# A change to a kernel

A Trainium2 kernel in Tile for eight cores. Each change is traced through the code before it is run; then its result is given, and at the end why.

## The inputs

From the reference program:

~~~python
kernel_name = 'mk_recurrent_d1_jaxref_r4_ee0288'
~~~

The reference program's inputs, by name, type and shape, before any split over the cores:

~~~text
L0_attn_x: bfloat16 [16, 512, 256]
L0_attn_norm_w: bfloat16 [256]
L0_attn_norm_b: bfloat16 [256]
L0_attn_in_proj_w: bfloat16 [1288, 256]
L0_attn_conv_w: bfloat16 [768, 4]
L0_attn_conv_b: bfloat16 [768]
L0_attn_dt_bias: bfloat16 [8]
L0_attn_A_log: bfloat16 [8]
L0_attn_D: bfloat16 [8]
L0_attn_rms_w: bfloat16 [512]
L0_attn_out_proj_w: bfloat16 [256, 512]
L0_ffn_tile_sigs: bfloat16 [8, 256]
L0_ffn_W: bfloat16 [8, 256, 256]
L0_ffn_b: bfloat16 [8, 256]
~~~

## The kernel

This version passes the check below.

~~~python
import contextlib
from concourse import mybir
import concourse.bass as bass
from concourse.libnrt import PhysicalAddress, get_dma_mask_from_physical, logical_to_physical_core_id
F32 = mybir.dt.float32
BF = mybir.dt.bfloat16
I32 = mybir.dt.int32
U32 = mybir.dt.uint32
AF = mybir.ActivationFunctionType
OP = mybir.AluOpType
AX = mybir.AxisListType
ET = mybir.EngineType
EPS = 1e-5
NT = 15
PIECES = ((0, 4), (4, 7), (7, 8))
def input_shard_spec():
    return {"L0_attn_x": (("core_a", "core_b", "hbm"), None, None)}
def kernel(tc, ins, outs):
    nc = tc.nc
    x, out = ins["L0_attn_x"], outs[0]
    V, S, G, P, Y = nc.vector, nc.scalar, nc.gpsimd, nc.tensor, nc.sync
    with contextlib.ExitStack() as es:
        cpool = es.enter_context(tc.sbuf_pool(name="consts", bufs=1))
        wk = es.enter_context(tc.sbuf_pool(name="work", bufs=2))
        pp = es.enter_context(tc.psum_pool(name="ps", bufs=1))
        dr = es.enter_context(tc.tile_pool(name="dr", bufs=1, space=bass.MemoryType.DRAM))
        man = es.enter_context(contextlib.ExitStack())
        man.enter_context(tc.manual_schedule(engines={ET.PE, ET.Activation, ET.Pool}))
        def C(shape, dt, name):
            return cpool.tile(shape, dt, name=name)
        NB = {"mm": 4, "la": 2, "st": 1, "o": 1}
        def PS(tag):
            return pp.tile([128, 512], F32, name=tag, tag=tag, bufs=NB[tag])
        X = C([128, 8, 256], BF, "X")
        for b in range(2):
            Y.dma_start(out=X[:, 4 * b:4 * b + 4, :], in_=x[b, :, :].rearrange("(t p) d -> p t d", p=128))
        ipw = ins["L0_attn_in_proj_w"]
        Wn = C([128, 10, 256], BF, "Wn")
        S.dma_start(out=Wn[:, 4:10, :], in_=ipw[512:1280, :].rearrange("(t p) d -> p t d", p=128))
        vr = C([14, 128], BF, "vr")
        cwn = C([6, 512], BF, "cwn")
        Wdn = C([8, 256], BF, "Wdn")
        Won = C([128, 2, 512], BF, "Won")
        S.dma_start(out=Wdn[:], in_=ipw[1280:1288, :])
        Y.dma_start(out=cwn[:], in_=ins["L0_attn_conv_w"][:, :].rearrange("(a p) k -> a (p k)", p=128))
        Y.dma_start(out=vr[0:2, :], in_=ins["L0_attn_norm_w"][:].rearrange("(a p) -> a p", p=128))
        Y.dma_start(out=vr[2:4, :], in_=ins["L0_attn_norm_b"][:].rearrange("(a p) -> a p", p=128))
        Y.dma_start(out=vr[4:10, :], in_=ins["L0_attn_conv_b"][:].rearrange("(a p) -> a p", p=128))
        Y.dma_start(out=vr[10:14, :], in_=ins["L0_attn_rms_w"][:].rearrange("(a p) -> a p", p=128))
        S.dma_start(out=Wn[:, 0:4, :], in_=ipw[0:512, :].rearrange("(t p) d -> p t d", p=128))
        S.dma_start(out=Won[:], in_=ins["L0_attn_out_proj_w"][:, :].rearrange("(t p) c -> p t c", p=128))
        fW = C([128, 16, 256], BF, "fW")
        Y.dma_start(out=fW[:], in_=ins["L0_ffn_W"][:, :, :].rearrange("e (k p) n -> p (e k) n", p=128))
        fb = C([1, 8, 256], BF, "fb")
        Y.dma_start(out=fb[:], in_=ins["L0_ffn_b"][:, :].rearrange("(o e) n -> o e n", o=1))
        idb = C([128, 128], BF, "idb")
        G.memset(idb[:], 1.0)
        G.affine_select(out=idb[:], in_=idb[:], compare_op=OP.is_equal, fill=0.0, base=0, pattern=[[-1, 128]], channel_multiplier=1)
        h8 = C([128, 3, 8], BF, "h8")
        sg = C([8, 256], BF, "sg")
        G.dma_start(out=sg[:], in_=ins["L0_ffn_tile_sigs"][:, :])
        G.dma_start(out=h8[:, 0, :], in_=ins["L0_attn_dt_bias"][:].partition_broadcast(128))
        G.dma_start(out=h8[:, 1, :], in_=ins["L0_attn_A_log"][:].partition_broadcast(128))
        G.dma_start(out=h8[:, 2, :], in_=ins["L0_attn_D"][:].partition_broadcast(128))
        onf = C([128, 128], F32, "onf")
        G.memset(onf[:], 1.0)
        onb = C([128, 128], BF, "onb")
        G.memset(onb[:], 1.0)
        zero = C([128, 256], BF, "zero")
        G.memset(zero[:], 0.0)
        U = C([128, 128], F32, "U")
        G.affine_select(out=U[:], in_=onf[:], compare_op=OP.is_ge, fill=0.0, base=0, pattern=[[1, 128]], channel_multiplier=-1)
        SL = C([128, 128], F32, "SL")
        G.affine_select(out=SL[:], in_=onf[:], compare_op=OP.is_gt, fill=0.0, base=0, pattern=[[-1, 128]], channel_multiplier=1)
        SLb = C([128, 128], BF, "SLb")
        G.affine_select(out=SLb[:], in_=onb[:], compare_op=OP.is_gt, fill=0.0, base=0, pattern=[[-1, 128]], channel_multiplier=1)
        SUb = C([128, 128], BF, "SUb")
        G.affine_select(out=SUb[:], in_=onb[:], compare_op=OP.is_gt, fill=0.0, base=0, pattern=[[1, 128]], channel_multiplier=-1)
        PRE = C([128, 12, 516], BF, "PRE")
        G.memset(PRE[:, :, 0:3], 0.0)
        thr = C([128, 8, 8], F32, "thr")
        G.iota(thr[:], pattern=[[0, 8], [128, 8]], base=0, channel_multiplier=0, allow_small_or_imprecise_dtypes=True)
        before = C([128, 8, 8], F32, "before")
        G.memset(before[:], 128.0)
        G.affine_select(out=before[:], in_=before[:], compare_op=OP.is_gt, fill=0.0, base=0, pattern=[[1, 8], [-1, 8]], channel_multiplier=0)
        slot = C([128, NT, 8], F32, "slot")
        G.iota(slot[:], pattern=[[128, NT], [0, 8]], base=0, channel_multiplier=0, allow_small_or_imprecise_dtypes=True)
        tie = C([128, 64], F32, "tie")
        G.iota(tie[:].rearrange("p (t e) -> p t e", e=8), pattern=[[0, 8], [-1, 8]], base=8, channel_multiplier=0, allow_small_or_imprecise_dtypes=True)
        eps = C([128, 1], F32, "eps")
        G.memset(eps[:], EPS)
        U8 = C([128, 128, 8], BF, "U8")
        G.affine_select(out=U8[:], in_=onb[:, 0:1].unsqueeze(2).to_broadcast([128, 128, 8]), compare_op=OP.is_ge, fill=0.0, base=0, pattern=[[1, 128], [0, 8]], channel_multiplier=-1)
        wl = C([128, 3, 64], F32, "wl")
        G.memset(wl[:], 0.0)
        onr = C([128, 1], BF, "onr")
        G.memset(onr[:], 1.0 / 512)
        warm = C([128, 1], F32, "warm")
        S.activation(warm[:], onf[:, 0:1], AF.Sqrt)
        def tr(dst, srcs):
            pt = PS("mm")
            ptb = pt[:].bitcast(BF).rearrange("p (k c) -> p k c", k=2)
            for i, src in enumerate(srcs):
                for k in range(2):
                    P.transpose(ptb[:, k, i * 128:(i + 1) * 128], src(k), idb[:])
            S.activation(dst, ptb[:, :, 0:128 * len(srcs)], AF.Copy)
        WT = C([128, 2, 1280], BF, "WT")
        WdT = C([128, 2, 8], BF, "WdT")
        xT = C([128, 2, 1024], BF, "xT")
        def wtr(c0, n):
            tr(WT[:, :, 128 * c0:128 * (c0 + n)], [lambda k, c=c: Wn[:, c, 128 * k:128 * k + 128] for c in range(c0, c0 + n)])
        mv = C([128, 8, 2], F32, "mv")
        st = C([128, 8, 6], F32, "st")
        rr = C([128, 2, 8], F32, "rr")
        rv = C([128, 2, 8], F32, "rv")
        XH = C([128, 8, 256], BF, "XH")
        XN = C([128, 8, 256], BF, "XN")
        xnT = C([128, 2, 1024], BF, "xnT")
        def stats(b):
            tb = slice(4 * b, 4 * b + 4)
            for t in range(4 * b, 4 * b + 4):
                V.bn_stats(out=st[:, t, :], in_=X[:, t, :])
            for t in range(4 * b, 4 * b + 4):
                V.bn_aggr(out=mv[:, t, :], in_=st[:, t, :])
            V.tensor_scalar(rr[:, 0, tb], mv[:, tb, 1], EPS, None, OP.add)
            V.scalar_tensor_tensor(out=rr[:, 1, tb], in0=rr[:, 0, tb], scalar=EPS, in1=mv[:, tb, 1], op0=OP.mult, op1=OP.add)
        def norm(b):
            tb = slice(4 * b, 4 * b + 4)
            S.activation(rv[:, :, tb], rr[:, :, tb], AF.Sqrt)
            V.reciprocal(out=rv[:, :, tb], in_=rv[:, :, tb])
            for t in range(4 * b, 4 * b + 4):
                V.tensor_scalar(XH[:, t, :], X[:, t, :], mv[:, t, 0:1], rv[:, 1, t:t + 1], OP.subtract, OP.mult)
        def flip(b):
            pt = PS("mm")
            ptb = pt[:].bitcast(BF).rearrange("p (k c) -> p k c", k=2)
            for i in range(4):
                for k in range(2):
                    P.transpose(ptb[:, k, i * 128:(i + 1) * 128], XH[:, 4 * b + i, k * 128:(k + 1) * 128], idb[:])
            for k in range(2):
                V.tensor_scalar(xnT[:, k, 512 * b:512 * b + 512], ptb[:, k, :], nw[:, k:k + 1], nb[:, k:k + 1], OP.mult, OP.add)
        def pre(b, cts, eng):
            for ct in cts:
                pq = PS("mm")
                for k in range(2):
                    P.matmul(pq[:], lhsT=WT[:, k, 512 + 128 * ct:640 + 128 * ct], rhs=xnT[:, k, 512 * b:512 * b + 512], start=k == 0, stop=k == 1)
                if eng is S:
                    S.activation(PRE[:, 6 * b + ct, 3:515], pq[:], AF.Copy)
                else:
                    V.tensor_copy(out=PRE[:, 6 * b + ct, 3:515], in_=pq[:])
        def xtr(b):
            tr(xT[:, :, 512 * b:512 * b + 512], [lambda k, t=t: X[:, t, 128 * k:128 * k + 128] for t in range(4 * b, 4 * b + 4)])
        stats(0)
        xtr(0)
        norm(0)
        sa = C([8, 256], F32, "sa")
        sn = C([8, 256], F32, "sn")
        sm = C([8, 1], F32, "sm")
        sp = C([8, 256], BF, "sp")
        V.tensor_scalar(sa[:], sg[:], 0.0, None, OP.is_gt)
        V.scalar_tensor_tensor(out=sn[:], in0=sg[:], scalar=0.0, in1=sa[:], op0=OP.is_lt, op1=OP.subtract)
        V.reduce_sum(out=sm[:], in_=sn[:], axis=AX.X)
        V.tensor_scalar(sm[:], sm[:], 1.0 / 256, None, OP.mult)
        V.tensor_scalar(sp[:], sn[:], sm[:], -1.0, OP.subtract, OP.mult)
        wtr(8, 2)
        vec = C([128, 40], F32, "vec")
        nw, nb, cb, rw, cwv = vec[:, 0:2], vec[:, 2:4], vec[:, 4:10], vec[:, 10:14], vec[:, 14:38]
        pv = PS("la")
        pvb = pv[:].bitcast(BF)
        cw3 = cwn[:].rearrange("a (p k) -> a p k", k=4)
        for k in range(4):
            P.transpose(pvb[:, 14 + 6 * k:20 + 6 * k], cw3[:, :, k], idb[:6, :6])
        P.transpose(pvb[:, 0:14], vr[:], idb[:14, :14])
        for k in range(2):
            P.transpose(pvb[:, 64 + 8 * k:72 + 8 * k], Wdn[:, 128 * k:128 * k + 128], idb[:8, :8])
            P.transpose(pvb[:, 80 + 8 * k:88 + 8 * k], sp[:, 128 * k:128 * k + 128], idb[:8, :8])
        V.tensor_copy(out=vec[:, 0:38], in_=pvb[:, 0:38])
        sT = C([128, 2, 8], BF, "sT")
        V.tensor_copy(out=sT[:], in_=pvb[:, 80:96].rearrange("p (k c) -> p k c", k=2))
        V.tensor_copy(out=WdT[:], in_=pvb[:, 64:80].rearrange("p (k c) -> p k c", k=2))
        flip(0)
        stats(1)
        xtr(1)
        wtr(4, 4)
        norm(1)
        pre(0, (4, 5), S)
        psc = PS("st")
        for t in range(8):
            for k in range(2):
                P.matmul(psc[:, 8 * t:8 * t + 8], lhsT=xT[:, k, 128 * t:128 * t + 128], rhs=sT[:, k, :], start=k == 0, stop=k == 1)
        flip(1)
        dg = C([128, 6, 4, 128], BF, "dg")
        cwv3 = cwv.rearrange("p (k c) -> p c k", c=6)
        for ct in (4, 5, 0, 1, 2, 3):
            G.affine_select(out=dg[:, ct, :, :], in_=cwv3[:, ct, :].unsqueeze(2).to_broadcast([128, 4, 128]), compare_op=OP.is_equal, fill=0.0, base=0, pattern=[[0, 4], [-1, 128]], channel_multiplier=1)
        pre(0, (0, 1, 2, 3), S)
        sc3 = psc[:, 0:64].rearrange("p (t e) -> p t e", e=8)
        mx = C([128, 8], F32, "mx")
        V.reduce_max(out=mx[:], in_=sc3, axis=AX.X)
        eq = C([128, 64], F32, "eq")
        eq3 = eq[:].rearrange("p (t e) -> p t e", e=8)
        V.tensor_tensor(out=eq3, in0=sc3, in1=mx[:].unsqueeze(2).to_broadcast([128, 8, 8]), op=OP.is_equal)
        V.tensor_tensor(out=eq[:], in0=eq[:], in1=tie[:], op=OP.mult)
        mx2 = C([128, 8], F32, "mx2")
        V.reduce_max(out=mx2[:], in_=eq3, axis=AX.X)
        mask = C([128, 64], BF, "mask")
        V.tensor_tensor(out=mask[:].rearrange("p (t e) -> p t e", e=8), in0=eq3, in1=mx2[:].unsqueeze(2).to_broadcast([128, 8, 8]), op=OP.is_equal)
        pp0 = PS("st")
        P.matmul(pp0[:, 0:64], lhsT=SUb[:], rhs=mask[:], start=True, stop=False, skip_group_check=True)
        for d in range(1, 8):
            P.matmul(pp0[:, 8 * d:64], lhsT=onb[:], rhs=mask[:, 0:64 - 8 * d], start=False, stop=d == 7, skip_group_check=True)
        for t in range(8):
            P.matmul(pp0[:, 64:72], lhsT=onb[:], rhs=mask[:, 8 * t:8 * t + 8], start=t == 0, stop=t == 7)
        pd = PS("la")
        for t in range(8):
            for k in range(2):
                P.matmul(pd[:, 8 * t:8 * t + 8], lhsT=xnT[:, k, 128 * t:128 * t + 128], rhs=WdT[:, k, :], start=k == 0, stop=k == 1)
        dv = C([128, 64], F32, "dv")
        V.tensor_tensor(out=dv[:].rearrange("p (t h) -> p t h", h=8), in0=pd[:, 0:64].rearrange("p (t h) -> p t h", h=8), in1=h8[:, 0, :].unsqueeze(1).to_broadcast([128, 8, 8]), op=OP.add)
        dt = C([128, 64], F32, "dt")
        S.activation(dt[:], dv[:], AF.Softplus)
        eA = C([128, 8], F32, "eA")
        S.activation(eA[:], h8[:, 1, :], AF.Exp)
        a = C([128, 64], F32, "a")
        V.scalar_tensor_tensor(out=a[:].rearrange("p (t h) -> p t h", h=8), in0=dt[:].rearrange("p (t h) -> p t h", h=8), scalar=-1.0, in1=eA[:].unsqueeze(1).to_broadcast([128, 8, 8]), op0=OP.mult, op1=OP.mult)
        ab = C([128, 64], BF, "ab")
        V.tensor_copy(out=ab[:], in_=a[:])
        g64 = C([128, 8, 8], F32, "g64")
        ntl = C([128, 8], F32, "ntl")
        V.tensor_tensor(out=g64[:], in0=pp0[:, 64:72].unsqueeze(2).to_broadcast([128, 8, 8]), in1=thr[:], op=OP.is_gt)
        V.reduce_sum(out=ntl[:], in_=g64[:], axis=AX.X)
        bas = C([128, 8], F32, "bas")
        V.tensor_tensor(out=g64[:], in0=ntl[:].unsqueeze(1).to_broadcast([128, 8, 8]), in1=before[:], op=OP.mult)
        V.reduce_sum(out=bas[:], in_=g64[:], axis=AX.X)
        ps8 = C([128, 8, 8], F32, "ps8")
        V.tensor_tensor(out=ps8[:], in0=pp0[:, 0:64].rearrange("p (t e) -> p t e", e=8), in1=bas[:].unsqueeze(1).to_broadcast([128, 8, 8]), op=OP.add)
        V.tensor_tensor(out=ps8[:], in0=ps8[:], in1=mask[:].rearrange("p (t e) -> p t e", e=8), op=OP.mult)
        posi = C([128, 8], U32, "posi")
        pos = C([128, 8], F32, "pos")
        V.reduce_sum(out=pos[:], in_=ps8[:], axis=AX.X)
        V.tensor_copy(out=posi[:], in_=pos[:])
        for t in range(8):
            V.tensor_scalar(XN[:, t, :], X[:, t, :], mv[:, t, 0:1], rv[:, 0, t:t + 1], OP.subtract, OP.mult)
        xg = dr.tile([NT * 128, 256], BF, name="xg")
        og = dr.tile([NT * 128, 256], BF, name="og")
        xgT = C([128, 2, NT * 128], BF, "xgT")
        xgs = C([128, NT, 256], BF, "xgs")
        sync = mybir.DependencyInfo(mybir.DependencyClass.Sync, mybir.DependencyReason.DATA)
        clear = Y.dma_start(out=xg[:].rearrange("(j p) d -> p j d", p=128), in_=zero[:].unsqueeze(1).to_broadcast([128, NT, 256])).ins
        puts = []
        for t in range(8):
            put = G.indirect_dma_start(out=xg[:], out_offset=bass.IndirectOffsetOnAxis(ap=posi[:, t:t + 1], axis=0), in_=XN[:, t, :], in_offset=None).ins
            for other in puts:
                tc.declare_no_dep(put, other, reason="distinct rows")
            if puts:
                tc.add_manual_dep(put, clear.name, sync, reason="rows cleared first")
            puts.append(put)
        get = Y.dma_start(out=xgs[:], in_=xg[:].rearrange("(j p) d -> p j d", p=128)).ins
        for put in puts:
            tc.add_manual_dep(get, put.name, sync, reason="all rows placed")
        pa = PS("o")
        P.matmul(pa[:, 0:64], lhsT=SL[:], rhs=a[:], start=True, stop=True)
        P.matmul(pa[:, 64:128], lhsT=onf[:], rhs=a[:], start=True, stop=True)
        P.matmul(pa[0:64, 128:256], lhsT=a[:], rhs=U[:], start=True, stop=True)
        Eac = C([64, 128], BF, "Eac")
        S.activation(Eac[:], pa[0:64, 128:256], AF.Exp)
        dE = dr.tile([64, 128], BF, name="dE")
        Y.dma_start(out=dE[:], in_=Eac[:])
        Eb = C([128, 6, 8, 128], BF, "Eb")
        for b in range(2):
            Y.dma_start(out=Eb[:, 3 * b:3 * b + 3, :, :], in_=dE[32 * b + 8:32 * b + 32, :].partition_broadcast(128))
        tot = C([128, 64], F32, "tot")
        V.tensor_copy(out=tot[:], in_=pa[:, 64:128])
        V.tensor_copy(out=wl[:, 0, :], in_=pa[:, 0:64])
        V.tensor_tensor(out=wl[:, 1, 0:56], in0=wl[:, 0, 0:56], in1=tot[:, 8:64], op=OP.add)
        V.tensor_tensor(out=wl[:, 2, 0:48], in0=wl[:, 1, 0:48], in1=tot[:, 16:64], op=OP.add)
        wd = C([128, 3, 64], BF, "wd")
        Lb = C([128, 8, 8, 128], BF, "Lb")
        def decay(t):
            Ua = wk.tile([128, 128, 8], BF, name="Ua")
            V.tensor_tensor(out=Ua[:], in0=ab[:, 8 * t:8 * t + 8].unsqueeze(1).to_broadcast([128, 128, 8]), in1=U8[:], op=OP.mult)
            for hh in range(2):
                pl = PS("la")
                P.matmul(pl[:], lhsT=SLb[:], rhs=Ua[:, :, 4 * hh:4 * hh + 4].rearrange("p l h -> p h l"), start=True, stop=True)
                S.activation(Lb[:, t, 4 * hh:4 * hh + 4, :], pl[:].rearrange("p (h l) -> p h l", h=4), AF.Exp)
            if t == 0:
                S.activation(wd[:], wl[:], AF.Exp)
        order = [(4,), (5,), (0,), (1,), (2,), (3,)]
        for t in range(8):
            decay(t)
            if t < 6:
                pre(1, order[t], V)
        wtr(0, 4)
        WoT = C([128, 4, 256], BF, "WoT")
        pt = PS("mm")
        ptb = pt[:].bitcast(BF).rearrange("p (c e) -> p c e", c=4)
        for ct in range(4):
            for e in range(2):
                P.transpose(ptb[:, ct, e * 128:(e + 1) * 128], Won[:, e, ct * 128:(ct + 1) * 128], idb[:])
        for ct in range(4):
            V.tensor_scalar(WoT[:, ct, :], ptb[:, ct, :], rw[:, ct:ct + 1], None, OP.mult)
        ends = C([128, 8], F32, "ends")
        V.scalar_tensor_tensor(out=ends[:], in0=ntl[:], scalar=128.0, in1=bas[:], op0=OP.mult, op1=OP.add)
        gs = C([128, NT, 8], F32, "gs")
        V.tensor_tensor(out=gs[:], in0=slot[:], in1=ends[:].unsqueeze(1).to_broadcast([128, NT, 8]), op=OP.is_ge)
        eid = C([128, NT], F32, "eid")
        V.reduce_sum(out=eid[:], in_=gs[:], axis=AX.X)
        eidi = C([128, NT], I32, "eidi")
        V.tensor_scalar(eidi[:], eid[:], 7.0, None, OP.min)
        xB = C([128, 6, 1024], BF, "xB")
        zT = C([128, 4, 1024], BF, "zT")
        dD = C([128, 4, 128], BF, "dD")
        Dc = C([128, 4], F32, "Dc")
        G.tensor_copy(out=Dc[0:64, :], in_=h8[0:64, 2, 0:8:2])
        G.tensor_copy(out=Dc[64:128, :], in_=h8[64:128, 2, 1:8:2])
        G.affine_select(out=dD[:], in_=Dc[:].unsqueeze(2).to_broadcast([128, 4, 128]), compare_op=OP.is_equal, fill=0.0, base=0, pattern=[[0, 4], [-1, 128]], channel_multiplier=1)
        def conv(b, cts):
            tb = slice(512 * b, 512 * b + 512)
            for ct in cts:
                pq = PS("mm")
                for k in range(4):
                    P.matmul(pq[:], lhsT=dg[:, ct, k, :], rhs=PRE[:, 6 * b + ct, k:k + 512], start=k == 0, stop=k == 3)
                S.activation(xB[:, ct, tb], pq[:], AF.Silu, bias=cb[:, ct:ct + 1])
        XS = C([128, 8, 640], BF, "XS")
        prev = C([128, 6, 512], BF, "prev")
        Q = XH
        gg = xT[:].rearrange("p k (t d) -> p (k t) d", d=256)
        def masks(t):
            ts_ = slice(128 * t, 128 * t + 128)
            pcb = PS("st")
            P.matmul(pcb[:, 0:128], lhsT=xB[:, 4, ts_], rhs=xB[:, 5, ts_], start=True, stop=True)
            CB = wk.tile([128, 128], BF, name="CB")
            V.tensor_tensor(out=CB[:], in0=pcb[:, 0:128], in1=U[:], op=OP.mult)
            V.tensor_tensor(out=Lb[:, t, :, :], in0=Lb[:, t, :, :], in1=CB[:].unsqueeze(1).to_broadcast([128, 8, 128]), op=OP.mult)
            if t % 4:
                E = Eb[:, 3 * (t // 4) + t % 4 - 1, :, :]
                V.tensor_tensor(out=E, in0=E, in1=xB[:, 5, ts_].unsqueeze(1).to_broadcast([128, 8, 128]), op=OP.mult)
        def rows(t):
            ts_ = slice(128 * t, 128 * t + 128)
            pt = PS("la")
            ptb = pt[:].bitcast(BF)
            nct = 5 if t % 4 < 3 else 4
            for ct in range(nct):
                P.transpose(ptb[:, 128 * ct:128 * ct + 128], xB[:, ct, ts_], idb[:])
            V.tensor_tensor(out=XS[:, t, 0:512].rearrange("p (d h) -> p d h", h=8), in0=ptb[:, 0:512].rearrange("p (h d) -> p d h", h=8), in1=dt[:, 8 * t:8 * t + 8].unsqueeze(1).to_broadcast([128, 64, 8]), op=OP.mult)
            if nct == 5:
                S.activation(XS[:, t, 512:640], ptb[:, 512:640], AF.Copy)
        def states(b, z):
            pst = PS("o")
            for c in range(z):
                t = 4 * b + c
                xd = wk.tile([128, 512], BF, name="xd", bufs=3)
                V.tensor_tensor(out=xd[:].rearrange("p (d h) -> p d h", h=8), in0=XS[:, t, 0:512].rearrange("p (d h) -> p d h", h=8), in1=wd[:, z - c - 1, 8 * t:8 * t + 8].unsqueeze(1).to_broadcast([128, 64, 8]), op=OP.mult)
                P.matmul(pst[:], lhsT=XS[:, t, 512:640], rhs=xd[:], start=c == 0, stop=c == z - 1)
            S.activation(prev[:, 3 * b + z - 1, :], pst[:], AF.Copy)
        ygs = {}
        def head(t):
            c = t % 4
            ts_ = slice(128 * t, 128 * t + 128)
            py = PS("la")
            for h in range(8):
                ct, ph = h // 2, 64 * (h % 2)
                o = py[ph:ph + 64, 128 * ct:128 * ct + 128]
                P.matmul(o, lhsT=XS[:, t, h:512:8], rhs=Lb[:, t, h, :], start=(h < 2), stop=False, tile_position=(0, ph), skip_group_check=True)
            if c:
                for h in range(8):
                    ct, ph = h // 2, 64 * (h % 2)
                    o = py[ph:ph + 64, 128 * ct:128 * ct + 128]
                    P.matmul(o, lhsT=prev[:, 3 * (t // 4) + c - 1, h:512:8], rhs=Eb[:, 3 * (t // 4) + c - 1, h, :], start=False, stop=False, tile_position=(0, ph), skip_group_check=True)
            for ct in range(4):
                P.matmul(py[:, 128 * ct:128 * ct + 128], lhsT=dD[:, ct, :], rhs=xB[:, ct, ts_], start=False, stop=ct == 3, skip_group_check=True)
            yg = wk.tile([128, 4, 128], BF, name="yg")
            V.tensor_tensor(out=yg[:], in0=py[:].rearrange("p (a l) -> p a l", a=4), in1=zT[:, :, ts_], op=OP.mult)
            ysq = wk.tile([128, 4, 128], BF, name="ysq")
            S.activation(ysq[:], yg[:], AF.Square)
            ygs[t] = yg, ysq
        OUTs = [C([128, p1 - p0, 256], BF, f"OUT{i}") for i, (p0, p1) in enumerate(PIECES)]
        every = [C([128, 7, p1 - p0, 256], BF, f"every{i}") for i, (p0, p1) in enumerate(PIECES)]
        piece_of = {t: (i, t - p0) for i, (p0, p1) in enumerate(PIECES) for t in range(p0, p1)}
        pos_ = {}
        def tail(t):
            yg, ysq = ygs[t]
            po = PS("o")
            for ct in range(4):
                P.matmul(po[:, 0:256], lhsT=yg[:, ct, :], rhs=WoT[:, ct, :], start=ct == 0, stop=ct == 3)
            for ct in range(4):
                P.matmul(po[:, 256:257], lhsT=ysq[:, ct, :], rhs=onr[:], start=ct == 0, stop=ct == 3)
            ms = wk.tile([128, 1], F32, name="ms")
            S.activation(ms[:], po[:, 256:257], AF.Sqrt, bias=eps[:])
            V.reciprocal(out=ms[:], in_=ms[:])
            pos_[t] = po, ms
        def final(t):
            i, j = piece_of[t]
            po, ms = pos_[t]
            o = OUTs[i][:, j, :]
            s2 = wk.tile([128, 256], BF, name="s2")
            V.scalar_tensor_tensor(out=s2[:], in0=po[:, 0:256], scalar=ms[:], in1=gg[:, t, :], op0=OP.mult, op1=OP.mult)
            V.tensor_tensor(out=o, in0=s2[:], in1=Q[:, t, :], op=OP.add)
        go = xgs
        fW4 = fW[:].rearrange("p (e k) n -> p e k n", k=2)
        def sorted_rows(j0):
            n = min(4, NT - j0)
            pt = PS("mm")
            ptb = pt[:].bitcast(BF).rearrange("p (k c) -> p k c", k=2)
            for j in range(n):
                for k in range(2):
                    P.transpose(ptb[:, k, j * 128:(j + 1) * 128], xgs[:, j0 + j, k * 128:(k + 1) * 128], idb[:])
            S.activation(xgT[:, :, 128 * j0:128 * (j0 + n)], ptb[:, :, 0:128 * n], AF.Copy)
        def ffn(j0):
            n = min(2, NT - j0)
            pf = PS("mm")
            for j in range(j0, j0 + n):
                o = pf[:, 256 * (j - j0):256 * (j - j0) + 256]
                e = P.value_load(eidi[0:1, j:j + 1], min_val=0, max_val=7)
                P.matmul(o, lhsT=onb[0:1, :], rhs=fb[:, bass.ds(e, 1), :], start=True, stop=False)
                for k in range(2):
                    P.matmul(o, lhsT=xgT[:, k, 128 * j:128 * j + 128], rhs=fW4[:, bass.ds(e, 1), k, :], start=False, stop=k == 1)
            S.activation(go[:, j0:j0 + n, :], pf[:, 0:256 * n].rearrange("p (j d) -> p j d", d=256), AF.Silu)
        def unsort():
            Y.dma_start(out=og[:].rearrange("(j p) d -> p j d", p=128), in_=go[:])
            for t in range(8):
                G.indirect_dma_start(out=gg[:, t, :], out_offset=None, in_=og[:], in_offset=bass.IndirectOffsetOnAxis(ap=posi[:, t:t + 1], axis=0))
        def gate(t, E):
            E.tensor_tensor(out=Q[:, t, :], in0=XN[:, t, :], in1=gg[:, t, :], op=OP.mult)
            E.tensor_tensor(out=Q[:, t, :], in0=Q[:, t, :], in1=X[:, t, :], op=OP.add)
        def zed1(b, ct):
            tb = slice(512 * b, 512 * b + 512)
            pq = PS("mm")
            for k in range(2):
                P.matmul(pq[:], lhsT=WT[:, k, 128 * ct:128 + 128 * ct], rhs=xnT[:, k, tb], start=k == 0, stop=k == 1)
            S.activation(zT[:, ct, tb], pq[:], AF.Silu)
        conv(0, (4, 5))
        conv(1, (4, 5))
        for t in range(4):
            masks(t)
        conv(0, (0, 1, 2, 3))
        for t in range(4):
            rows(t)
        conv(1, (0,))
        sorted_rows(0)
        states(0, 1)
        conv(1, (1,))
        ffn(0)
        states(0, 2)
        conv(1, (2,))
        ffn(2)
        sorted_rows(4)
        states(0, 3)
        conv(1, (3,))
        ffn(4)
        for t in range(4, 8):
            masks(t)
        rows(4)
        rows(5)
        ffn(6)
        rows(6)
        rows(7)
        zed1(0, 0)
        sorted_rows(8)
        zed1(0, 1)
        ffn(8)
        states(1, 1)
        zed1(0, 2)
        ffn(10)
        sorted_rows(12)
        states(1, 2)
        zed1(0, 3)
        ffn(12)
        states(1, 3)
        zed1(1, 0)
        ffn(14)
        unsort()
        head(0)
        head(1)
        zed1(1, 1)
        tail(0)
        zed1(1, 2)
        gate(0, V)
        final(0)
        zed1(1, 3)
        for t in range(4, 8):
            gate(t, G)
        head(2)
        tail(1)
        gate(1, V)
        final(1)
        head(3)
        tail(2)
        gate(2, V)
        final(2)
        head(4)
        tail(3)
        gate(3, V)
        final(3)
        head(5)
        tail(4)
        final(4)
        man.close()
        cc = es.enter_context(tc.collective(replica_groups=[list(range(8))], shared_outs=[e[:] for e in every], sems=len(PIECES)))
        def send(i):
            for arm in tc.SwitchCoreId([ET.Pool]):
                rank = arm.logical % 8
                phys = [logical_to_physical_core_id(arm.logical - rank + r, arm.node_id_4, trn_type="TRN2") for r in range(8)]
                masks_ = [get_dma_mask_from_physical(p, phys[0]) for p in phys]
                if rank:
                    to = PhysicalAddress.from_phys(phys[0], node_id=arm.node_id_4)
                    cc.remote_dma(every[i][:, rank - 1, :, :].rearrange("p t d -> p (t d)"), OUTs[i][:].rearrange("p t d -> p (t d)"), remote_sem=cc.sems[i], pid=to.pnc, routing_id=arm.pa.rid, dma_engine_mask=masks_[rank])
                else:
                    if i == 0:
                        cc.wait_entry_barrier(synchronizes=[every[0][:]])
                    cc.wait_inc(cc.sems[i], sum(bin(m).count("1") for m in masks_[1:]), acquire=[every[i][:]])
        def store(i):
            p0, p1 = PIECES[i]
            b, c0 = p0 // 4, p0 % 4
            for arm in tc.SwitchCoreId([ET.SP]):
                if arm.logical % 8 == 0:
                    for r in range(8):
                        src = every[i][:, r - 1, :, :] if r else OUTs[i][:]
                        Y.dma_start(out=out[2 * r + b, 128 * c0:128 * (c0 + p1 - p0), :].rearrange("(t p) d -> p t d", p=128), in_=src)
        send(0)
        head(6)
        tail(5)
        final(5)
        head(7)
        tail(6)
        final(6)
        send(1)
        tail(7)
        final(7)
        send(2)
        for i in range(len(PIECES)):
            store(i)
~~~

## The check

Each version is built for the chip and then run in the instruction-level simulator with its race detector on. The run must end, and the outputs must be finite and agree with the reference within bounds. A version can fail by a data race, a semaphore race, a deadlock, NaN or inf, wrong values, a read of memory that it has not written, or a refusal by the build. The simulator fills memory that was never written with NaN and refuses most reads of bytes that still belong to an earlier tile. Tile gives a tile its slot at its first write; tiles of one tag take their slots in the order in which the code first writes them, while other ready work may be reordered; a deadlock over slots is found when the kernel is built.

## Change 1, to the kernel above

~~~diff
--- before.py
+++ after.py
@@ -12,7 +12,7 @@
 ET = mybir.EngineType
 EPS = 1e-5
 NT = 15
-PIECES = ((0, 4), (4, 7), (7, 8))
+PIECES = ((0, 4), (4, 6), (6, 7), (7, 8))
 def input_shard_spec():
     return {"L0_attn_x": (("core_a", "core_b", "hbm"), None, None)}
 def kernel(tc, ins, outs):
@@ -28,39 +28,41 @@
         man.enter_context(tc.manual_schedule(engines={ET.PE, ET.Activation, ET.Pool}))
         def C(shape, dt, name):
             return cpool.tile(shape, dt, name=name)
-        NB = {"mm": 4, "la": 2, "st": 1, "o": 1}
+        NB = {"mm": 3, "la": 2, "st": 2, "o": 1}
         def PS(tag):
             return pp.tile([128, 512], F32, name=tag, tag=tag, bufs=NB[tag])
         X = C([128, 8, 256], BF, "X")
-        for b in range(2):
-            Y.dma_start(out=X[:, 4 * b:4 * b + 4, :], in_=x[b, :, :].rearrange("(t p) d -> p t d", p=128))
-        ipw = ins["L0_attn_in_proj_w"]
-        Wn = C([128, 10, 256], BF, "Wn")
-        S.dma_start(out=Wn[:, 4:10, :], in_=ipw[512:1280, :].rearrange("(t p) d -> p t d", p=128))
         vr = C([14, 128], BF, "vr")
         cwn = C([6, 512], BF, "cwn")
         Wdn = C([8, 256], BF, "Wdn")
+        Wn = C([128, 10, 256], BF, "Wn")
         Won = C([128, 2, 512], BF, "Won")
-        S.dma_start(out=Wdn[:], in_=ipw[1280:1288, :])
-        Y.dma_start(out=cwn[:], in_=ins["L0_attn_conv_w"][:, :].rearrange("(a p) k -> a (p k)", p=128))
-        Y.dma_start(out=vr[0:2, :], in_=ins["L0_attn_norm_w"][:].rearrange("(a p) -> a p", p=128))
-        Y.dma_start(out=vr[2:4, :], in_=ins["L0_attn_norm_b"][:].rearrange("(a p) -> a p", p=128))
-        Y.dma_start(out=vr[4:10, :], in_=ins["L0_attn_conv_b"][:].rearrange("(a p) -> a p", p=128))
-        Y.dma_start(out=vr[10:14, :], in_=ins["L0_attn_rms_w"][:].rearrange("(a p) -> a p", p=128))
-        S.dma_start(out=Wn[:, 0:4, :], in_=ipw[0:512, :].rearrange("(t p) d -> p t d", p=128))
-        S.dma_start(out=Won[:], in_=ins["L0_attn_out_proj_w"][:, :].rearrange("(t p) c -> p t c", p=128))
         fW = C([128, 16, 256], BF, "fW")
+        fb = C([1, 8, 256], BF, "fb")
+        h8 = C([128, 3, 8], BF, "h8")
+        sg = C([8, 256], BF, "sg")
+        ipw = ins["L0_attn_in_proj_w"]
+        def rows_of(name):
+            return ins[name][:].rearrange("(a p) -> a p", p=128)
+        Y.dma_start(out=X[:, 0:4, :], in_=x[0, :, :].rearrange("(t p) d -> p t d", p=128))
+        Y.dma_start(out=vr[0:2, :], in_=rows_of("L0_attn_norm_w"))
+        Y.dma_start(out=vr[2:4, :], in_=rows_of("L0_attn_norm_b"))
+        Y.dma_start(out=X[:, 4:8, :], in_=x[1, :, :].rearrange("(t p) d -> p t d", p=128))
+        S.dma_start(out=Wn[:, 4:10, :], in_=ipw[512:1280, :].rearrange("(t p) d -> p t d", p=128))
+        S.dma_start(out=cwn[:], in_=ins["L0_attn_conv_w"][:, :].rearrange("(a p) k -> a (p k)", p=128))
+        S.dma_start(out=vr[4:10, :], in_=rows_of("L0_attn_conv_b"))
+        S.dma_start(out=vr[10:14, :], in_=rows_of("L0_attn_rms_w"))
+        Y.dma_start(out=Wn[:, 0:4, :], in_=ipw[0:512, :].rearrange("(t p) d -> p t d", p=128))
+        Y.dma_start(out=Won[:], in_=ins["L0_attn_out_proj_w"][:, :].rearrange("(t p) c -> p t c", p=128))
         Y.dma_start(out=fW[:], in_=ins["L0_ffn_W"][:, :, :].rearrange("e (k p) n -> p (e k) n", p=128))
-        fb = C([1, 8, 256], BF, "fb")
         Y.dma_start(out=fb[:], in_=ins["L0_ffn_b"][:, :].rearrange("(o e) n -> o e n", o=1))
         idb = C([128, 128], BF, "idb")
         G.memset(idb[:], 1.0)
         G.affine_select(out=idb[:], in_=idb[:], compare_op=OP.is_equal, fill=0.0, base=0, pattern=[[-1, 128]], channel_multiplier=1)
-        h8 = C([128, 3, 8], BF, "h8")
-        sg = C([8, 256], BF, "sg")
+        G.dma_start(out=h8[:, 1, :], in_=ins["L0_attn_A_log"][:].partition_broadcast(128))
+        G.dma_start(out=Wdn[:], in_=ipw[1280:1288, :])
         G.dma_start(out=sg[:], in_=ins["L0_ffn_tile_sigs"][:, :])
         G.dma_start(out=h8[:, 0, :], in_=ins["L0_attn_dt_bias"][:].partition_broadcast(128))
-        G.dma_start(out=h8[:, 1, :], in_=ins["L0_attn_A_log"][:].partition_broadcast(128))
         G.dma_start(out=h8[:, 2, :], in_=ins["L0_attn_D"][:].partition_broadcast(128))
         onf = C([128, 128], F32, "onf")
         G.memset(onf[:], 1.0)
@@ -95,8 +97,16 @@
         G.memset(wl[:], 0.0)
         onr = C([128, 1], BF, "onr")
         G.memset(onr[:], 1.0 / 512)
+        eA = C([128, 8], F32, "eA")
+        S.activation(eA[:], h8[:, 1, :], AF.Exp)
         warm = C([128, 1], F32, "warm")
         S.activation(warm[:], onf[:, 0:1], AF.Sqrt)
+        hot = C([128, 512], BF, "hot")
+        V.memset(hot[:], 0.0)
+        def heat(n):
+            for _ in range(n):
+                ph = PS("o")
+                P.matmul(ph[:], lhsT=hot[:, 0:128], rhs=hot[:], start=True, stop=True)
         def tr(dst, srcs):
             pt = PS("mm")
             ptb = pt[:].bitcast(BF).rearrange("p (k c) -> p k c", k=2)
@@ -149,8 +159,10 @@
                     V.tensor_copy(out=PRE[:, 6 * b + ct, 3:515], in_=pq[:])
         def xtr(b):
             tr(xT[:, :, 512 * b:512 * b + 512], [lambda k, t=t: X[:, t, 128 * k:128 * k + 128] for t in range(4 * b, 4 * b + 4)])
+        heat(5)
         stats(0)
         xtr(0)
+        heat(2)
         norm(0)
         sa = C([8, 256], F32, "sa")
         sn = C([8, 256], F32, "sn")
@@ -177,11 +189,12 @@
         sT = C([128, 2, 8], BF, "sT")
         V.tensor_copy(out=sT[:], in_=pvb[:, 80:96].rearrange("p (k c) -> p k c", k=2))
         V.tensor_copy(out=WdT[:], in_=pvb[:, 64:80].rearrange("p (k c) -> p k c", k=2))
+        xtr(1)
         flip(0)
+        wtr(4, 4)
         stats(1)
-        xtr(1)
-        wtr(4, 4)
         norm(1)
+        S.activation(warm[:], onf[:, 0:1], AF.Softplus)
         pre(0, (4, 5), S)
         psc = PS("st")
         for t in range(8):
@@ -192,7 +205,20 @@
         cwv3 = cwv.rearrange("p (k c) -> p c k", c=6)
         for ct in (4, 5, 0, 1, 2, 3):
             G.affine_select(out=dg[:, ct, :, :], in_=cwv3[:, ct, :].unsqueeze(2).to_broadcast([128, 4, 128]), compare_op=OP.is_equal, fill=0.0, base=0, pattern=[[0, 4], [-1, 128]], channel_multiplier=1)
-        pre(0, (0, 1, 2, 3), S)
+        pd = PS("la")
+        for t in range(8):
+            for k in range(2):
+                P.matmul(pd[:, 8 * t:8 * t + 8], lhsT=xnT[:, k, 128 * t:128 * t + 128], rhs=WdT[:, k, :], start=k == 0, stop=k == 1)
+        dv = C([128, 64], F32, "dv")
+        V.tensor_tensor(out=dv[:].rearrange("p (t h) -> p t h", h=8), in0=pd[:, 0:64].rearrange("p (t h) -> p t h", h=8), in1=h8[:, 0, :].unsqueeze(1).to_broadcast([128, 8, 8]), op=OP.add)
+        dt = C([128, 64], F32, "dt")
+        S.activation(dt[:], dv[:], AF.Softplus)
+        S.activation(warm[:], onf[:, 0:1], AF.Exp)
+        a = C([128, 64], F32, "a")
+        V.scalar_tensor_tensor(out=a[:].rearrange("p (t h) -> p t h", h=8), in0=dt[:].rearrange("p (t h) -> p t h", h=8), scalar=-1.0, in1=eA[:].unsqueeze(1).to_broadcast([128, 8, 8]), op0=OP.mult, op1=OP.mult)
+        ab = C([128, 64], BF, "ab")
+        V.tensor_copy(out=ab[:], in_=a[:])
+        pre(0, (0, 1, 2, 3), V)
         sc3 = psc[:, 0:64].rearrange("p (t e) -> p t e", e=8)
         mx = C([128, 8], F32, "mx")
         V.reduce_max(out=mx[:], in_=sc3, axis=AX.X)
@@ -210,20 +236,6 @@
             P.matmul(pp0[:, 8 * d:64], lhsT=onb[:], rhs=mask[:, 0:64 - 8 * d], start=False, stop=d == 7, skip_group_check=True)
         for t in range(8):
             P.matmul(pp0[:, 64:72], lhsT=onb[:], rhs=mask[:, 8 * t:8 * t + 8], start=t == 0, stop=t == 7)
-        pd = PS("la")
-        for t in range(8):
-            for k in range(2):
-                P.matmul(pd[:, 8 * t:8 * t + 8], lhsT=xnT[:, k, 128 * t:128 * t + 128], rhs=WdT[:, k, :], start=k == 0, stop=k == 1)
-        dv = C([128, 64], F32, "dv")
-        V.tensor_tensor(out=dv[:].rearrange("p (t h) -> p t h", h=8), in0=pd[:, 0:64].rearrange("p (t h) -> p t h", h=8), in1=h8[:, 0, :].unsqueeze(1).to_broadcast([128, 8, 8]), op=OP.add)
-        dt = C([128, 64], F32, "dt")
-        S.activation(dt[:], dv[:], AF.Softplus)
-        eA = C([128, 8], F32, "eA")
-        S.activation(eA[:], h8[:, 1, :], AF.Exp)
-        a = C([128, 64], F32, "a")
-        V.scalar_tensor_tensor(out=a[:].rearrange("p (t h) -> p t h", h=8), in0=dt[:].rearrange("p (t h) -> p t h", h=8), scalar=-1.0, in1=eA[:].unsqueeze(1).to_broadcast([128, 8, 8]), op0=OP.mult, op1=OP.mult)
-        ab = C([128, 64], BF, "ab")
-        V.tensor_copy(out=ab[:], in_=a[:])
         g64 = C([128, 8, 8], F32, "g64")
         ntl = C([128, 8], F32, "ntl")
         V.tensor_tensor(out=g64[:], in0=pp0[:, 64:72].unsqueeze(2).to_broadcast([128, 8, 8]), in1=thr[:], op=OP.is_gt)
@@ -379,7 +391,7 @@
         pos_ = {}
         def tail(t):
             yg, ysq = ygs[t]
-            po = PS("o")
+            po = PS("mm")
             for ct in range(4):
                 P.matmul(po[:, 0:256], lhsT=yg[:, ct, :], rhs=WoT[:, ct, :], start=ct == 0, stop=ct == 3)
             for ct in range(4):
@@ -430,53 +442,59 @@
             S.activation(zT[:, ct, tb], pq[:], AF.Silu)
         conv(0, (4, 5))
         conv(1, (4, 5))
-        for t in range(4):
-            masks(t)
-        conv(0, (0, 1, 2, 3))
-        for t in range(4):
-            rows(t)
+        masks(0)
+        for ct in range(4):
+            conv(0, (ct,))
+            if ct < 3:
+                masks(ct + 1)
         conv(1, (0,))
         sorted_rows(0)
-        states(0, 1)
+        rows(0)
         conv(1, (1,))
         ffn(0)
-        states(0, 2)
+        rows(1)
         conv(1, (2,))
         ffn(2)
         sorted_rows(4)
-        states(0, 3)
+        rows(2)
         conv(1, (3,))
         ffn(4)
-        for t in range(4, 8):
-            masks(t)
-        rows(4)
-        rows(5)
+        rows(3)
+        states(0, 1)
         ffn(6)
-        rows(6)
-        rows(7)
+        sorted_rows(8)
+        masks(4)
+        masks(5)
+        states(0, 2)
+        ffn(8)
         zed1(0, 0)
-        sorted_rows(8)
+        states(0, 3)
+        sorted_rows(12)
+        ffn(10)
+        masks(6)
         zed1(0, 1)
-        ffn(8)
-        states(1, 1)
+        masks(7)
+        ffn(12)
         zed1(0, 2)
-        ffn(10)
-        sorted_rows(12)
-        states(1, 2)
-        zed1(0, 3)
-        ffn(12)
-        states(1, 3)
-        zed1(1, 0)
         ffn(14)
         unsort()
+        zed1(0, 3)
+        rows(4)
+        zed1(1, 0)
+        rows(5)
+        zed1(1, 1)
+        rows(6)
+        zed1(1, 2)
+        rows(7)
+        zed1(1, 3)
+        states(1, 1)
         head(0)
+        states(1, 2)
         head(1)
-        zed1(1, 1)
         tail(0)
-        zed1(1, 2)
+        states(1, 3)
         gate(0, V)
         final(0)
-        zed1(1, 3)
         for t in range(4, 8):
             gate(t, G)
         head(2)
@@ -491,9 +509,6 @@
         tail(3)
         gate(3, V)
         final(3)
-        head(5)
-        tail(4)
-        final(4)
         man.close()
         cc = es.enter_context(tc.collective(replica_groups=[list(range(8))], shared_outs=[e[:] for e in every], sems=len(PIECES)))
         def send(i):
@@ -513,19 +528,24 @@
             b, c0 = p0 // 4, p0 % 4
             for arm in tc.SwitchCoreId([ET.SP]):
                 if arm.logical % 8 == 0:
-                    for r in range(8):
-                        src = every[i][:, r - 1, :, :] if r else OUTs[i][:]
-                        Y.dma_start(out=out[2 * r + b, 128 * c0:128 * (c0 + p1 - p0), :].rearrange("(t p) d -> p t d", p=128), in_=src)
+                    o = out.rearrange("(r b) (t p) d -> b p r t d", b=2, p=128)[b]
+                    Y.dma_start(out=o[:, 0, c0:c0 + p1 - p0, :], in_=OUTs[i][:])
+                    for t in range(p1 - p0):
+                        Y.dma_start(out=o[:, 1:8, c0 + t, :], in_=every[i][:, :, t, :])
         send(0)
+        head(5)
+        tail(4)
+        final(4)
         head(6)
         tail(5)
         final(5)
+        send(1)
         head(7)
         tail(6)
         final(6)
-        send(1)
+        send(2)
         tail(7)
         final(7)
-        send(2)
+        send(3)
         for i in range(len(PIECES)):
             store(i)
~~~

### Trace

1. Hunks in order.
 - `PIECES` becomes four pieces, which sets `OUTs`, `every`, `sems=len(PIECES)`, the sends and the stores.
 - `NB` becomes mm 3, la 2, st 2, o 1.
 - Loads are reordered and moved among the Y, S and G queues, with the helper `rows_of`.
 - `eA` moves to the front, two table-warming activations on `warm` appear, and `hot`/`heat` write tag `o`.
 - `xtr(1)` moves before `flip(0)`, and `wtr(4, 4)` before `stats(1)`.
 - The `pd`/`dv`/`dt`/`a`/`ab` block moves up, and `pre(0, (0, 1, 2, 3), V)` changes engine.
 - `tail` takes tag `mm`.
 - The middle section is reordered.
 - `man.close()` comes before `head(5)`, and the sends shift.
 - `store` uses one rearranged view.

2. PSUM space. 3+2+2+1 = 8 tiles of 128x512 fp32, 2 KiB each, so eight banks. That is exactly what the Trainium skill's PSUM page gives per partition. The sum fits.

3. SBUF space. The only sizeable growth is `hot`, at 1024 bytes. Per partition, with small tiles rounded to 32 bytes:
 - constants through `fb`: 25344
 - through `warm`: 45536
 - through `xnT`: 67456
 - through `pos`: 78400
 - `xgT` and `xgs`: 93760
 - `Eac`, `Eb`, `tot`, `wd`, `Lb`: 123328
 - through `eidi`: 126016
 - `xB`, `zT`, `dD`, `Dc`: 147552
 - `XS`, `prev`: 163936
 - `OUTs` 4096 and `every` 28672: 196704
 - `hot`: 197728
 - work pool (Ua 4096, CB 512, xd 3072, yg 2048, ysq 2048, ms 64, s2 1024 = 12864): 210592

 Against about 208 KiB, about 2,200 bytes remain. It is tight, but it fits. Splitting pieces leaves the `OUTs` and `every` totals unchanged.

4. Loads. Does each byte still have a writer before its first read? `vr` gets 0:2 and 2:4 on Y, and 4:10 and 10:14 on S; `P.transpose(pvb[:, 0:14], vr[:], ...)` follows all four in code. `Wn` gets 4:10 on S and 0:4 on Y. `Wdn` is on G, and `sg` and the three rows of `h8` are on G before their use. `X` is loaded in two halves. Every region is covered, and Tile places the waits.

5. `S.activation(eA[:], h8[:, 1, :], AF.Exp)` stands early in the ordered S stream. It waits for the G load of row 1, which sits behind one memset and one select on G. Neither needs S, so no cycle forms. `warm` is written by S alone and never read. Its input `onf` is memset earlier.

6. `heat`. `V.memset(hot[:], 0.0)` precedes the matmul, whose operands are bf16 [128,128] and [128,512] with a one-bank output. Seven `ph` tiles go through the single `o` slot. Each has one PE writer and no reader, so release follows the write. `pa = PS("o")` comes later on PE and uses `start=True` on each region. Its three writes are single matmuls, so clearing bits between them loses nothing. No stale accumulation arises.

7. Front order. PE runs `xtr(1)`, `flip(0)`, `wtr(4, 4)`, `pre(0,(4,5))`, `psc`, `flip(1)`, `pd`, `pre(0,(0..3))`. S runs the xtr copy, the wtr copy, the `norm(1)` square root, warm, two PRE copies, `dt`, and warm. Could `dt` starve PE? `dt` needs `dv`, which needs `pd`. `pd` needs `xnT` from `flip(1)`, `WdT`, and an `la` slot. `pv` and `pd` are the first two `la` tiles, so both slots are free. The four later `mm` tiles are emptied by V, which has no wait on anything behind them. V is not manually ordered, so Tile emits ready work. No cycle here.

8. Tag `st`: `psc` takes slot 0, `pp0` slot 1, `masks(0)` slot 0 once `mx` and `eq` have read `psc`, and `masks(1)` slot 1 after `ps8`. All those readers are V instructions before that point. This closes.

9. Middle data order.
 - `masks(0)` needs `xB` rows 4 and 5 from `conv(0,(4,5))`; masks 4 to 7 need `conv(1,(4,5))`. Both convs come first.
 - `rows(0)` follows conv(0) for ct 0..3.
 - `states(0,1)` follows `rows(3)`, so XS 0..2 exist for all three states.
 - `rows(4..7)` follow `conv(1,(3,))` and precede `states(1,1)`.
 - `head(1)` reads `prev` 0 and `head(5)` reads `prev` 3, both written earlier.
 - All eight `zed1` calls precede `head(0)`.

10. Sorted rows. `ffn(0)`, `ffn(2)` use tiles 0..3; `sorted_rows(4)` precedes `ffn(4)`, `ffn(6)`; `sorted_rows(8)` precedes `ffn(8)`, `ffn(10)`; `sorted_rows(12)` (n = 3) precedes `ffn(12)`, `ffn(14)`. `go` aliases `xgs`. `ffn(6)` writes 6..7, already transposed, and `ffn(14)` writes tile 14, transposed in `sorted_rows(12)`. No unsaved row is overwritten.

11. Tail in `mm`. After the last `zed1`, only `tail` uses the tag, with three slots. `final(0)` releases `po` 0 before `tail(1)` in code, and so on to 7. The S square root reads column 256, and V reads 0:256 after `ms`, so the two engines are ordered by data as well. `states(1,2)` and `states(1,3)` alone hold `o`, and each is emptied by an S copy. `yg` with two slots: `head(2)` needs `tail(0)`, and `head(7)` needs `tail(5)`; both come earlier.

12. After `man.close()`, could PE reorder `head(5)` or `tail(4)` inside a bank? `head` sets `start=(h < 2)` once per half, and later matmuls rely on those coming first. `tail`'s column-256 group clears the bank's bits after the first group has ended. Code order gives the right sums. The printed lines do not show the scheduler departing from that order among PE writes of one tile, though this remains a mild exposure.

13. Sends. `send(0)` follows `final(3)`; `send(1)` needs t = 4, 5 and follows `final(5)`; `send(2)` needs t = 6 and follows `final(6)`; `send(3)` follows `final(7)`. Indices 0..3 meet four semaphores. Rank 0 waits per piece on its own semaphore for the sum of masks 1..7, with `acquire=[every[i][:]]`. Only sends come after on Pool, and no sender waits on rank 0's later work. G's gates 4 to 7 come before `send(0)`.

14. Store. The view of `out`, [16,512,256], becomes [2,128,8,4,256], and `[b]` gives [128,8,4,256]. Pieces give (b,c0,n) = (0,0,4), (1,0,2), (1,2,1), (1,3,1). The first DMA is [128,n,256] on both sides; the loop is [128,7,256] on both sides. `every` row r-1 lands at r. Each (r,b,t) is written once. The output row is 2r+b and the column block is t*128+p, which matches "(r b) (t p)".

15. Weighing. No certain fault was found. The riskiest new access is `every[i][:, :, t, :]` for the added fourth piece, closed by `cc.wait_inc(cc.sems[i], ...)` with its `acquire`. What remains is the PE order after `man.close()` and the roughly 2,200 bytes of SBUF slack. The forecast is that it passes.

Verdict before the run: it passes the check (chance of passing: 86 in 100).

### Result

The version passed the check.

## Why change 1 passed

A near version produced NaN or inf:

~~~text
concourse.bass_interp.WorkerFailure: Worker process crashed during simulation: 1 (exit code 1), 2 (exit code 1), 3 (exit code 1), 4 (exit code 1), 5 (exit code 1), 6 (exit code 1), 7 (exit code 1), 8 (exit code 1)
Worker 1 raised bass_rust.NonfiniteError: dt.float32@eA_170_set:[[8, 128], [1, 1]]_acted has 128 nonfinite elements, 100%
(The other workers' errors are in this exception's `raised`, and on stderr.)
~~~

From that version to this one:

~~~diff
--- before.py
+++ after.py
@@ -101,5 +101,5 @@
         S.activation(eA[:], h8[:, 1, :], AF.Exp)
         warm = C([128, 1], F32, "warm")
-        S.activation(warm[:], eA[:, 0:1], AF.Sqrt)
+        S.activation(warm[:], onf[:, 0:1], AF.Sqrt)
         hot = C([128, 512], BF, "hot")
         V.memset(hot[:], 0.0)
@@ -195,5 +195,5 @@
         stats(1)
         norm(1)
-        S.activation(warm[:], eA[:, 0:1], AF.Softplus)
+        S.activation(warm[:], onf[:, 0:1], AF.Softplus)
         pre(0, (4, 5), S)
         psc = PS("st")
@@ -214,5 +214,5 @@
         dt = C([128, 64], F32, "dt")
         S.activation(dt[:], dv[:], AF.Softplus)
-        S.activation(warm[:], eA[:, 0:1], AF.Exp)
+        S.activation(warm[:], onf[:, 0:1], AF.Exp)
         a = C([128, 64], F32, "a")
         V.scalar_tensor_tensor(out=a[:].rearrange("p (t h) -> p t h", h=8), in0=dt[:].rearrange("p (t h) -> p t h", h=8), scalar=-1.0, in1=eA[:].unsqueeze(1).to_broadcast([128, 8, 8]), op0=OP.mult, op1=OP.mult)
~~~

Three activations write only `warm`, which nothing reads, but the message above shows the simulator stopping on a nonfinite activation result all the same. Their input decides. Here all three read `onf[:, 0:1]`, filled by `G.memset(onf[:], 1.0)`, so square root, softplus and exponential give about 1, 1.31 and 2.72, whatever the inputs.

The near version read `eA[:, 0:1]` instead. The message above names `eA`, pattern `[[8, 128], [1, 1]]`, `_acted`: one column of the eight-wide tile, 128 partitions, after the activation. All 128 are bad, as `partition_broadcast(128)` gives every partition the same value. `eA` is already `AF.Exp` of `A_log`, positive and, in this version, good enough for `a`. A square root of a positive finite number stays finite, so likely `AF.Exp` of `eA` overflowed, or `AF.Softplus` if the simulator forms the exponential inside it. The message does not say which, and the values of `A_log` are not printed.

The rule, from the message: a dummy activation's result must be finite too. The elementwise function is applied for real, as the ScalarE page's `func(scale * in + bias)` says. Whether a chip would mind an infinite `warm` was not run.

The trace in hindsight. The forecast was right. Step 5 came nearest: "Its input `onf` is memset earlier" names the source but not the value 1.0, and never asks whether the results are finite.

False steps. Step 3: "through `warm`: 45536" is 45568 and "through `xnT`: 67456" is 67488, since `eA` now stands before `warm`; its total is right. Step 11: "`states(1,2)` and `states(1,3)` alone hold `o`" omits `states(1,1)`, also after the last `zed1`. Step 13: "Rank 0 waits per piece": `cc.wait_inc` only declares the count; the later reads of `every[i]` wait.

Step 12 rested on a guess about order after `man.close()`. The pass settles that and the roughly 2,200 bytes for the checker.

To carry over. When a change adds activations only to load a table, check that the function of the operand's actual value is finite, even if the result is never read; a constant input such as 1.0 settles it where a data-dependent one does not.
